# A change to a kernel

A Trainium2 kernel in raw Bass. Each change is traced through the code before it is run; then its result is given, and at the end why.

## The inputs

From the reference program:

~~~python
kernel_name = 'mk_cond_resid_d4_seqx_r4_5d671f'
~~~

The reference program's inputs, by name, type and shape:

~~~text
x: float32 [128, 64, 1024]
cond_128: float32 [128, 128]
fside_S_0: float32 [64]
L0_cond_weight: float32 [64, 16, 9]
L0_cond_c_weight: float32 [64, 128]
L1_cond_W0: float32 [128, 128]
L1_cond_b0: float32 [128]
L1_cond_W1: float32 [128, 128]
L1_cond_b1: float32 [128]
L1_cond_W2: float32 [128, 8]
L1_cond_b2: float32 [8]
L1_cond_weight: float32 [8, 64, 64, 1]
L1_cond_bias_k: float32 [8, 64]
L2_cond_W0: float32 [128, 128]
L2_cond_b0: float32 [128]
L2_cond_W1: float32 [128, 128]
L2_cond_b1: float32 [128]
L2_cond_W2: float32 [128, 8]
L2_cond_b2: float32 [8]
L2_cond_weight: float32 [8, 64, 64, 1]
L2_cond_bias_k: float32 [8, 64]
L3_cond_W0: float32 [128, 128]
L3_cond_b0: float32 [128]
L3_cond_W1: float32 [128, 128]
L3_cond_b1: float32 [128]
L3_cond_W2: float32 [128, 8]
L3_cond_b2: float32 [8]
L3_cond_weight: float32 [8, 64, 64, 1]
L3_cond_bias_k: float32 [8, 64]
~~~

## The kernel

This version passes the check below.

~~~python
from contextlib import ExitStack
import numpy as np
import concourse.bass as bass
from concourse import mybir
F32 = mybir.dt.float32
F32R = mybir.dt.float32r
ALU = mybir.AluOpType
ACT = mybir.ActivationFunctionType
AX_X = mybir.AxisListType.X
B, C, L = 128, 64, 1024
G, CG = 4, 16
TAPS, PAD = 9, 4
PH = 8
J = L // PH
QP = PH // 2
JX = J + 1
S = 4
NQ = B // S
PR = S // 2
D = 128
K = 8
KR = K + 1
PARTS = 3
NL = 3
N = S * J
NH = C // 2
NG = 4
TG = NH // NG
NTAB = NL * TG
BIAS_TURNS = (6, 13)
BIAS_PRODUCTS = (2, 9, 15)
CONV_AFTER = {5: (0, 0), 6: (0, 1), 7: (0, 2), 8: (0, 3), 11: (1, 0), 12: (1, 1), 14: (1, 2), 15: (1, 3), 19: (2, 0), 21: (2, 1)}
SPLIT_AT = {2: 1, 11: 2, 18: 3}
POOL_LOW = (1, 2)
ACT_ALONE = (0, 1)
DVE_ALONE = (2, 3)
YHIGH_AT = 17
YLOW_AT = 19
RS = 4
CH = 4
CW = NH * 2 * C // CH
NET = dict(cond=B, w0=NL * D, b01=2 * NL, cw=C, fcol=1, w1=NL * D, w2=NL * K)
FIRST = NET["cond"] + NET["w0"] + NET["b01"]
KEPT = dict(ident=128, parity=2)
ROW = dict(frow=C, b2=NL * K)
TOEP = dict(toep=2 * G * 128, eye_tap=2 * 128)
def columns(tile, widths):
    out, at = {}, 0
    for name, n in widths.items():
        out[name] = tile[:, at:at + n]
        at += n
    return out
def cond_resid_kernel(nc, x_h, net_h, kept_h, row_h, toep_h, mixrow_h, mats_h, out_h):
    with ExitStack() as ctx:
        def sb(name, shape, dt=F32):
            return ctx.enter_context(nc.sbuf_tensor(name, shape, dt))
        def sem(name):
            return ctx.enter_context(nc.semaphore(name))
        bank = [ctx.enter_context(nc.psum_tensor(f"bank{i}", [128, 512], F32)) for i in range(8)]
        conv_ps, mix_ps = bank[0:4], bank[4:6]
        pair_ps, comp_ps = bank[6], bank[7]
        hid1_bank, hid2_bank = (bank[4], bank[6], bank[7]), bank[1:4]
        t_bank = (bank[4], bank[6], bank[7], bank[2], bank[3])
        TB = len(t_bank)
        table = [sb(f"table{n}", [128, B // 2, C]) for n in range(NL)]
        early = columns(table[2][:].rearrange("p b c -> p (b c)"), dict(net=sum(NET.values()), mixrow=NL * K * C))
        net = early["net"]
        mixrow = early["mixrow"][0:C + 1].rearrange("p (n m) -> p n m", n=NL)
        kept = sb("kept", [128, sum(KEPT.values())])
        row = sb("row", [1, sum(ROW.values())])
        part = columns(net, NET)
        cond, cw = part["cond"], part["cw"]
        ident, parity = columns(kept, KEPT).values()
        w0, w1, w2 = (part[n].rearrange("p (n m) -> p n m", n=NL) for n in ("w0", "w1", "w2"))
        b01 = part["b01"].rearrange("p (t n) -> p t n", t=2)
        fcol = part["fcol"][0:C, :]
        frow, b2 = columns(row, ROW).values()
        toep_hi = sb("toep_hi", [128, 2, G, 128], F32R)
        toep_lo = sb("toep_lo", [128, 2, G, 128], F32R)
        ybuf = sb("ybuf", [128, 2, 3, S * QP * J], F32R)
        mrow = ybuf[:, 1, 1:3].rearrange("p t f -> p (t f)")
        ones = sb("ones", [1, B])
        top = sb("top", [B, NL])
        expo = sb("expo", [B, NL, K])
        total = sb("total", [B, NL])
        recip = sb("recip", [B, NL])
        att = sb("att", [B, NL, K])
        mix_f = sb("mix_f", [128, S * G, 2, CG])
        att_pad = mix_f[:].rearrange("b a r o -> b (a r o)")[:, 0:NL * (128 + RS * KR)].bitcast(F32R)
        att_parts = att_pad.rearrange("b (n z) -> b n z", n=NL)[:, :, 0:RS * KR].rearrange(
            "b n (k t) -> b n k t", t=RS)
        att_t = sb("att_t", [128, NL, B], F32R)
        vrow = sb("vrow", [B, C])
        vcol = sb("vcol", [C + 1, B])
        vdup = sb("vdup", [B, G, 2, CG])
        beta = sb("beta", [128, B])
        x_sb = sb("x_sb", [128, 2, G, S, JX])
        x_hi = sb("x_hi", [128, 2, G, S, JX], F32R)
        x_lo = sb("x_lo", [128, 2, G, S, JX], F32R)
        conv_sb = sb("conv_sb", [128, 2, G, N])
        out_sb = sb("out_sb", [128, 2, S, QP * J])
        y_sb, y_hi, y_lo = (ybuf[:, :, t].rearrange("p r (h s j) -> p r h s j", h=QP, s=S) for t in range(3))
        y_sb = y_sb.bitcast(F32)
        mats = x_sb[:, 1].rearrange("p g s j -> p (g s j)")[:, 0:CW]
        mats_hi = conv_sb[:, 1].rearrange("p g n -> p (g n)")[:, 0:CW].bitcast(F32R)
        mats_lo = out_sb[:, 0].rearrange("p s n -> p (s n)")[:, 0:CW].bitcast(F32R)
        vadd = out_sb[:, 0].rearrange("p s n -> p (s n)")[:, CW:CW + C]
        second = columns(out_sb[:, 1].rearrange("p s n -> p (s n)"), dict(TOEP, hid1=NL * B, hid2=NL * B))
        toep, eye_tap = second["toep"], second["eye_tap"]
        toep_all = out_sb[:, 1].rearrange("p s n -> p (s n)")[:, 0:sum(TOEP.values())]
        hid1, hid2 = (second[n].rearrange("p (n b) -> p n b", n=NL) for n in ("hid1", "hid2"))
        a1_pair = sb("a1_pair", [128, 2, PR, C])
        a2_diag = sb("a2_diag", [128, 2, PR, 2 * C])
        a3_diag = sb("a3_diag", [128, 2, PR, 2 * C])
        a21_dup = sb("a21_dup", [128, 2, PR, 2, CG, G])
        mix_hi = sb("mix_hi", [128, 2, S, 128], F32R)
        mix_lo = sb("mix_lo", [128, 2, S, 128], F32R)
        net0_in, net_in, kept_in, toep_in, mats_in, mixrow_in, tab_in = (
            sem(n) for n in ("net0_in", "net_in", "kept_in", "toep_in", "mats_in", "mixrow_in", "tab_in"))
        mrow_zero = sem("mrow_zero")
        mats_hi_set, mats_lo_set, parts_zero, parts_set = (
            sem(n) for n in ("mats_hi_set", "mats_lo_set", "parts_zero", "parts_set"))
        x_in = [sem("x_in0"), sem("x_in1")]
        stored = [sem("stored0"), sem("stored1")]
        ones_set, toep_set, zeros_set = sem("ones_set"), sem("toep_set"), sem("zeros_set")
        hid1_ps, hid1_set, hid2_ps, hid2_set = sem("hid1_ps"), sem("hid1_set"), sem("hid2_ps"), sem("hid2_set")
        c0_ps, c0_set = sem("c0_ps"), sem("c0_set")
        logit_ps, centred, exp_set, att_set = sem("logit_ps"), sem("centred"), sem("exp_set"), sem("att_set")
        softmax_chain, bias_chain = sem("softmax_chain"), sem("bias_chain")
        att_t_ps, att_t_set = sem("att_t_ps"), sem("att_t_set")
        prod_ps, vrow_set, vcol_ps, vcol_set = sem("prod_ps"), sem("vrow_set"), sem("vcol_ps"), sem("vcol_set")
        tab_ps, tab_act, tab_dve = sem("tab_ps"), sem("tab_act"), sem("tab_dve")
        toep_hi_set, toep_lo_set = sem("toep_hi_set"), sem("toep_lo_set")
        xhi_set, xlo_set, conv_done, conv_out = (sem(n) for n in ("xhi_set", "xlo_set", "conv_done", "conv_out"))
        moved = [sem("moved0"), sem("moved1")]
        yhi_set, ylo_set, a3_in = sem("yhi_set"), sem("ylo_set"), sem("a3_in")
        pair_in, a21_ps, a21_set, comp_done = sem("pair_in"), sem("a21_ps"), sem("a21_set"), sem("comp_done")
        mixf_set, mixhi_set, mixlo_set = sem("mixf_set"), sem("mixhi_set"), sem("mixlo_set")
        mix_done, out_act, out_dve = sem("mix_done"), sem("out_act"), sem("out_dve")
        def act_halves(t):
            return () if t in DVE_ALONE else (0, 1) if t in ACT_ALONE else (0,)
        def dve_halves(t):
            return () if t in ACT_ALONE else (0, 1) if t in DVE_ALONE else (1,)
        def act_banks(t):
            return sum(bool(act_halves(u)) for u in range(t))
        def dve_banks(t):
            return sum(bool(dve_halves(u)) for u in range(t))
        PEEL = 4
        def wait(eng, s, value):
            if not isinstance(value, int) or value > 0:
                eng.wait_ge(s, value)
        block = ctx.enter_context(nc.Block())
        @block.sync
        def _(sp):
            def load(q, par):
                sp.dma_start(x_sb[:, par].rearrange("p g s j -> p (g s j)"),
                             x_h[bass.ds(q * 128, 128), :]).then_inc(x_in[par], 16)
            def store(q, par):
                sp.wait_ge(out_dve, q + 1)
                sp.wait_ge(out_act, 3 * q + 3)
                sp.dma_start(out_h[bass.ds(q * 128, 128), :],
                             out_sb[:, par].rearrange("p s n -> p (s n)")).then_inc(stored[par], 16)
            def move(q, par, g):
                if g == 0:
                    wait(sp, ylo_set, q - 1)
                sp.wait_ge(conv_out, 4 * q + g + 1)
                sp.dma_start(y_sb[g::G, par].rearrange("p h s j -> p h (s j)"),
                             conv_sb[:, par, g, :]).then_inc(moved[par], 16)
            sp.dma_start(net[:, 0:FIRST], net_h[:, 0:FIRST]).then_inc(net0_in, 16)
            sp.dma_start(net[:, FIRST:], net_h[:, FIRST:]).then_inc(net_in, 16)
            sp.dma_start(row[:], row_h).then_inc(net_in, 16)
            sp.dma_start(mats, mats_h).then_inc(mats_in, 16)
            sp.dma_start(kept[:], kept_h).then_inc(kept_in, 16)
            sp.dma_start(toep_all, toep_h).then_inc(toep_in, 16)
            load(0, 0)
            sp.wait_ge(mrow_zero, 2)
            for i, (src, ready) in enumerate(((mats_hi, mats_hi_set), (mats_hi, mats_hi_set), (mats_lo, mats_lo_set))):
                sp.wait_ge(ready, 1)
                sp.dma_start(mrow[i::RS].rearrange("k (c n) -> k c n", c=CH).bitcast(F32),
                             src.bitcast(F32)).then_inc(tab_in, 16)
            sp.dma_start(mixrow, mixrow_h).then_inc(mixrow_in, 16)
            load(1, 1)
            sp.wait_ge(xhi_set, 1)
            sp.wait_ge(xlo_set, 1)
            load(2, 0)
            sp.wait_ge(tab_in, 16 * PARTS)
            for g in range(G):
                move(0, 0, g)
            def step(q, par):
                if not isinstance(q, int) or q + 2 < NQ:
                    sp.wait_ge(xhi_set, q + 1)
                    sp.wait_ge(xlo_set, q + 1)
                    load(q + 2, par)
                move(q, par, 0)
                if not isinstance(q, int) or q >= 3:
                    store(q - 3, 1 - par)
                for g in range(1, G):
                    move(q, par, g)
            for q in range(1, PEEL):
                step(q, q % 2)
            with sp.Fori(PEEL // 2, NQ // 2 - 1) as it:
                step(2 * it, 0)
                step(2 * it + 1, 1)
            step(NQ - 2, 0)
            step(NQ - 1, 1)
            for q in range(NQ - 3, NQ - 1):
                store(q, q % 2)
            for h in range(2):
                sp.wait_ge(out_act, 3 * (NQ - 1) + h + 1)
                sp.wait_ge(out_dve, NQ + h)
                rows = slice((NQ - 1) * 128, NQ * 128)
                sp.dma_start(out_h[rows, h * 2 * QP * J:(h + 1) * 2 * QP * J],
                             out_sb[:, 1, 2 * h:2 * h + 2].rearrange("p s n -> p (s n)")).then_inc(stored[1], 16)
            sp.wait_ge(stored[0], 16 * (NQ // 2))
            sp.wait_ge(stored[1], 16 * (NQ // 2 + 1))
        @block.gpsimd
        def _(pool):
            nc.gpsimd.memset(ones[:], 1.0).then_inc(ones_set, 1)
            nc.gpsimd.memset(vcol[:], 1.0).then_inc(ones_set, 1)
            nc.gpsimd.memset(mrow[:, 2 * CW:].bitcast(F32), 0.0).then_inc(mrow_zero, 1)
            nc.gpsimd.memset(att_pad.bitcast(F32), 0.0).then_inc(parts_zero, 1)
            pool.wait_ge(parts_zero, 1)
            nc.gpsimd.memset(att_parts[:, :, K:KR, 0:PARTS:2].bitcast(F32), 1.0).then_inc(parts_zero, 1)
            nc.gpsimd.memset(a2_diag[:], 0.0).then_inc(zeros_set, 1)
            nc.gpsimd.memset(a3_diag[:], 0.0).then_inc(zeros_set, 1)
            pool.wait_ge(zeros_set, 2)
            pool.wait_ge(toep_in, 16)
            taps = toep.rearrange("p (d g m) -> p d g m", d=2, g=G)
            eyes = eye_tap.rearrange("p (d o m) -> p d o m", d=2, o=1)
            nc.gpsimd.tensor_tensor(taps, taps, eyes.to_broadcast([128, 2, G, 128]), ALU.add).then_inc(toep_set, 1)
            def lower_mats(q, par):
                wait(pool, a21_ps, q - 1)
                wait(pool, a3_in, 2 * q if not isinstance(q, int) or q > 1 else 0)
                here = bass.ds(PR * q, PR)
                wait(pool, pair_in, 3 * q)
                nc.gpsimd.tensor_copy(a1_pair[:, par], table[0][:, here, :]).then_inc(pair_in, 1)
                for h in range(2):
                    rows = slice(C * h, C * h + C)
                    pool.wait_ge(pair_in, 3 * q + h + 1)
                    nc.gpsimd.tensor_copy(a2_diag[rows, par, :, C * h:C * h + C],
                                          table[1][rows, here, :]).then_inc(pair_in, 1)
            def upper_mats(q, par):
                wait(pool, comp_done, q - 1)
                pool.wait_ge(pair_in, 3 * q + 3)
                here = bass.ds(PR * q, PR)
                for h in range(2):
                    rows = slice(C * h, C * h + C)
                    wait(pool, a3_in, 2 * q + h)
                    nc.gpsimd.tensor_copy(a3_diag[rows, par, :, C * h:C * h + C],
                                          table[2][rows, here, :]).then_inc(a3_in, 1)
            def tables_full(t):
                pool.wait_ge(tab_act, act_banks(t))
                pool.wait_ge(tab_dve, dve_banks(t))
            for q in POOL_LOW:
                par = q % 2
                pool.wait_ge(xhi_set, q + 1)
                wait(pool, conv_done, 4 * q - 4)
                pool.wait_ge(xlo_set, q)
                nc.gpsimd.tensor_tensor(x_lo[:, par].rearrange("p g s j -> p (g s j)"),
                                        x_sb[:, par].rearrange("p g s j -> p (g s j)"),
                                        x_hi[:, par].rearrange("p g s j -> p (g s j)").bitcast(F32),
                                        ALU.subtract).then_inc(xlo_set, 1)
            tables_full(2 * TG)
            lower_mats(0, 0)
            lower_mats(1, 1)
            pool.wait_ge(pair_in, 6)
            tables_full(NTAB)
            upper_mats(0, 0)
            upper_mats(1, 1)
            def step(q, par):
                lower_mats(q, par)
                upper_mats(q, par)
            for q in range(2, PEEL):
                step(q, q % 2)
            with pool.Fori(PEEL // 2, NQ // 2) as it:
                step(2 * it, 0)
                step(2 * it + 1, 1)
        @block.tensor
        def _(pe):
            mm = nc.tensor.matmul
            def conv(q, par, g, banks=G):
                if g == 0:
                    pe.wait_ge(xhi_set, q + 1)
                    pe.wait_ge(xlo_set, q + 1)
                wait(pe, conv_out, 4 * q + g + 1 - banks)
                o = conv_ps[g % banks][:, :].rearrange("p (s j) -> p s j", s=S)
                for i, (w, v) in enumerate(((toep_hi, x_hi), (toep_lo, x_hi), (toep_hi, x_lo))):
                    for d in range(2):
                        last = mm(o, w[:, d, g, :], v[:, par, g, :, d:d + J], start=i + d == 0, stop=i + d == 3)
                last.then_inc(conv_done, 1)
            def compose_lower(q, par):
                pe.wait_ge(pair_in, 3 * q + 3)
                wait(pe, a21_set, 2 * q)
                for pr in range(PR):
                    last = mm(pair_ps[:, C * pr:C * pr + C], a2_diag[:, par, pr, :], a1_pair[:, par, pr, :],
                              start=True, stop=True)
                last.then_inc(a21_ps, 1)
            def compose_upper(q, par):
                pe.wait_ge(a21_set, 2 * q + 2)
                pe.wait_ge(a3_in, 2 * q + 2)
                wait(pe, mixf_set, 2 * q)
                for pr in range(PR):
                    last = mm(comp_ps[:, 128 * pr:128 * pr + 128],
                              a21_dup[:, par, pr].rearrange("p r i g -> p (r i g)"), a3_diag[:, par, pr, :],
                              start=True, stop=True)
                last.then_inc(comp_done, 1)
            def mix(q, par, s):
                if s == 0:
                    pe.wait_ge(yhi_set, q + 1)
                    pe.wait_ge(ylo_set, q + 1)
                    pe.wait_ge(mixlo_set, q + 1)
                if isinstance(q, int) and q == NQ - 1 and s == S // 2:
                    pe.wait_ge(yhi_set, NQ + 1)
                    pe.wait_ge(ylo_set, NQ + 1)
                if s == 3:
                    pe.wait_ge(out_dve, q + 1)
                else:
                    wait(pe, out_act, 3 * q + s - 1)
                m_hi, m_lo = mix_hi[:, par, s, :], mix_lo[:, par, s, :]
                v_hi, v_lo = y_hi[:, par, :, s, :], y_lo[:, par, :, s, :]
                o = mix_ps[s % 2][:, :].rearrange("p (h j) -> p h j", h=QP)
                mm(o, m_hi, v_hi, start=True, stop=False)
                mm(o, m_lo, v_hi, start=False, stop=False)
                mm(o, m_hi, v_lo, start=False, stop=True).then_inc(mix_done, 1)
            pe.wait_ge(net0_in, 16)
            for n in range(NL):
                mm(hid1_bank[n][:, 0:B], w0[:, n, :], cond, start=True, stop=True).then_inc(hid1_ps, 1)
            pe.wait_ge(net_in, 32)
            for n in range(NL):
                pe.wait_ge(hid1_set, n + 1)
                mm(hid2_bank[n][:, 0:B], w1[:, n, :], hid1[:, n, :], start=True, stop=True).then_inc(hid2_ps, 1)
            pe.wait_ge(ones_set, 2)
            logits = bank[4][:, 0:NL * K]
            mm(logits, ones[:], b2, start=True, stop=False)
            for n in range(NL):
                pe.wait_ge(hid2_set, n + 1)
                mm(logits[:, K * n:K * n + K], hid2[:, n, :], w2[:, n, :], start=False,
                   stop=n == NL - 1).then_inc(logit_ps, 1)
            mm(bank[5][:, 0:C], cond, cw, start=True, stop=False)
            mm(bank[5][:, 0:C], ones[:], frow, start=False, stop=True).then_inc(c0_ps, 1)
            mm(bank[6][0:C, 0:B], cw, cond, start=True, stop=True).then_inc(c0_ps, 1)
            def bias_products(n):
                if n == 0:
                    pe.wait_ge(mixrow_in, 16)
                    pe.wait_ge(c0_set, 2)
                else:
                    pe.wait_ge(vcol_set, n)
                mm(bank[5][:, :], vcol[:], mixrow[:, n, :], start=True, stop=True).then_inc(prod_ps, 1)
            def bias_turn(n):
                pe.wait_ge(vrow_set, n + 1)
                nc.tensor.transpose(bank[5][0:C, 0:B], vrow[:], ident).then_inc(vcol_ps, 1)
            pe.wait_ge(parts_set, 2)
            pe.wait_ge(kept_in, 16)
            for n in range(NL):
                last = nc.tensor.transpose(bank[7][:, B * n:B * n + B], att_pad[:, 128 * n:128 * n + 128].bitcast(F32),
                                           ident)
            last.then_inc(att_t_ps, 1)
            pe.wait_ge(att_t_set, 1)
            pe.wait_ge(tab_in, 16 * PARTS)
            pe.wait_ge(c0_set, 2)
            for t in range(NTAB):
                n, c = divmod(t, TG)
                if t >= TB:
                    pe.wait_ge(tab_act, act_banks(t - TB + 1))
                    pe.wait_ge(tab_dve, dve_banks(t - TB + 1))
                for i in range(NG):
                    at = 2 * C * (NG * c + i)
                    last = mm(t_bank[t % TB][:, B * i:B * i + B], mrow[:, at:at + 2 * C], att_t[:, n, :],
                              start=True, stop=True)
                last.then_inc(tab_ps, 1)
                if t in CONV_AFTER:
                    q, g = CONV_AFTER[t]
                    if (q, g) == (0, 0):
                        pe.wait_ge(toep_hi_set, 1)
                        pe.wait_ge(toep_lo_set, 1)
                    conv(q, q % 2, g, banks=2)
                if t in BIAS_PRODUCTS:
                    bias_products(BIAS_PRODUCTS.index(t))
                if t in BIAS_TURNS:
                    bias_turn(BIAS_TURNS.index(t))
            pe.wait_ge(vrow_set, NL)
            nc.tensor.transpose(bank[5][:, 0:B], vdup[:].rearrange("b g r o -> b (g r o)"),
                                ident).then_inc(vcol_ps, 1)
            conv(2, 0, 2, banks=2)
            pe.wait_ge(tab_act, act_banks(NTAB))
            pe.wait_ge(tab_dve, dve_banks(NTAB))
            compose_lower(0, 0)
            conv(2, 0, 3, banks=2)
            compose_upper(0, 0)
            compose_lower(1, 1)
            pe.wait_ge(conv_out, 12)
            conv(3, 1, 0)
            mix(0, 0, 0)
            pe.wait_ge(vcol_set, NL)
            mix(0, 0, 1)
            compose_upper(1, 1)
            mix(0, 0, 2)
            mix(0, 0, 3)
            conv(3, 1, 1)
            def step(q, par, done=0):
                for g in range(G):
                    if g >= done:
                        conv(q, par, g)
                    if g == 0:
                        compose_lower(q - 1, 1 - par)
                    mix(q - 2, par, g)
                    if g == 1:
                        compose_upper(q - 1, 1 - par)
            step(3, 1, done=2)
            with pe.Fori(PEEL // 2, NQ // 2) as it:
                step(2 * it, 0)
                step(2 * it + 1, 1)
            compose_lower(NQ - 1, 1)
            for s in range(S // 2):
                mix(NQ - 2, 0, s)
            compose_upper(NQ - 1, 1)
            for s in range(S // 2, S):
                mix(NQ - 2, 0, s)
            for s in range(S):
                mix(NQ - 1, 1, s)
        @block.scalar
        def _(act):
            def x_high(q, it, par):
                act.wait_ge(x_in[par], 16 * it + 16)
                wait(act, conv_done, 4 * q - 4)
                nc.scalar.activation(x_hi[:, par].rearrange("p g s j -> p (g s j)"),
                                     x_sb[:, par].rearrange("p g s j -> p (g s j)"), ACT.Copy).then_inc(xhi_set, 1)
            def conv_copy(q, it, par, g, banks=G):
                act.wait_ge(conv_done, 4 * q + g + 1)
                if g == 0:
                    wait(act, moved[par], 16 * G * it)
                nc.scalar.activation(conv_sb[:, par, g, :], conv_ps[g % banks][:, :], ACT.Copy).then_inc(conv_out, 1)
            def y_high(q, it, par):
                act.wait_ge(moved[par], 16 * G * it + 16 * G)
                if par == 1:
                    act.wait_ge(tab_ps, NTAB)
                nc.scalar.activation(y_hi[:, par].rearrange("p h s j -> p (h s j)"),
                                     y_sb[:, par].rearrange("p h s j -> p (h s j)"), ACT.Copy).then_inc(yhi_set, 1)
            def a21_copy(q, par):
                act.wait_ge(a21_ps, q + 1)
                wait(act, comp_done, q - 1)
                for pr in range(PR):
                    src = pair_ps[:, C * pr:C * pr + C].rearrange("p (o g i) -> p o i g", g=G, o=1)
                    nc.scalar.activation(a21_dup[:, par, pr], src.to_broadcast([128, 2, CG, G]),
                                         ACT.Copy).then_inc(a21_set, 1)
            def mix_high(q, par):
                act.wait_ge(mixf_set, 2 * q + 2)
                nc.scalar.activation(mix_hi[:, par].rearrange("p s n -> p (s n)"),
                                     mix_f[:].rearrange("p a r o -> p (a r o)"), ACT.Copy).then_inc(mixhi_set, 1)
            def finish(q, it, par, s):
                act.wait_ge(mix_done, 4 * q + s + 1)
                if s == 0:
                    wait(act, stored[par], 16 * it)
                nc.scalar.activation(out_sb[:, par, s, :], mix_ps[s % 2][:, :], ACT.Identity,
                                     bias=beta[:, bass.ds(S * q + s, 1)]).then_inc(out_act, 1)
            for n in range(NL):
                act.wait_ge(hid1_ps, n + 1)
                if n == 0:
                    act.wait_ge(net0_in, 16)
                nc.scalar.activation(hid1[:, n, :], hid1_bank[n][:, 0:B], ACT.Gelu,
                                     bias=b01[:, 0, n:n + 1]).then_inc(hid1_set, 1)
            for n in range(NL):
                act.wait_ge(hid2_ps, n + 1)
                nc.scalar.activation(hid2[:, n, :], hid2_bank[n][:, 0:B], ACT.Gelu,
                                     bias=b01[:, 1, n:n + 1]).then_inc(hid2_set, 1)
            act.wait_ge(centred, 1)
            nc.scalar.activation(expo[:], expo[:], ACT.Exp).then_inc(exp_set, 1)
            act.wait_ge(toep_set, 1)
            nc.scalar.activation(toep_hi[:].rearrange("p d g m -> p (d g m)"), toep,
                                 ACT.Copy).then_inc(toep_hi_set, 1)
            x_high(0, 0, 0)
            def table_bank(t):
                n, c = divmod(t, TG)
                act.wait_ge(tab_ps, t + 1)
                for half in act_halves(t):
                    src = t_bank[t % TB][C * half:C * half + C, :].rearrange("m (i p h) -> m p i h", i=NG, h=2)
                    at = NH * half + NG * c
                    for h in range(2):
                        last = nc.scalar.activation(table[n][C * h:C * h + C, :, at:at + NG],
                                                    src[:, :, :, h], ACT.Copy)
                    if half == act_halves(t)[-1]:
                        last.then_inc(tab_act, 1)
            for t in range(NTAB):
                table_bank(t)
                if t - 1 in CONV_AFTER:
                    q, g = CONV_AFTER[t - 1]
                    conv_copy(q, q // 2, q % 2, g, banks=2)
                if t == YHIGH_AT:
                    y_high(0, 0, 0)
                if t in SPLIT_AT:
                    q = SPLIT_AT[t]
                    x_high(q, q // 2, q % 2)
                if t - 1 in BIAS_TURNS:
                    act.wait_ge(vcol_ps, BIAS_TURNS.index(t - 1) + 1)
                    nc.scalar.activation(vcol[0:C, :], bank[5][0:C, 0:B], ACT.Copy).then_inc(vcol_set, 1)
            conv_copy(2, 1, 0, 2, banks=2)
            a21_copy(0, 0)
            y_high(1, 0, 1)
            conv_copy(2, 1, 0, 3, banks=2)
            act.wait_ge(vcol_ps, NL)
            nc.scalar.activation(beta[:], bank[5][:, 0:B], ACT.Copy).then_inc(vcol_set, 1)
            a21_copy(1, 1)
            mix_high(0, 0)
            conv_copy(3, 1, 1, 0)
            act.wait_ge(vcol_set, NL)
            finish(0, 0, 0, 0)
            x_high(4, 2, 0)
            mix_high(1, 1)
            finish(0, 0, 0, 2)
            def step(q, it, par, it_next, done=0):
                if not done and (not isinstance(q, int) or q + 1 < NQ):
                    x_high(q + 1, it_next, 1 - par)
                finish(q - 3, 0, 1 - par, 3)
                if not done:
                    conv_copy(q, it, par, 0)
                a21_copy(q - 1, 1 - par)
                finish(q - 2, it - 1, par, 0)
                conv_copy(q, it, par, 1)
                conv_copy(q, it, par, 2)
                mix_high(q - 1, 1 - par)
                finish(q - 2, it - 1, par, 2)
                conv_copy(q, it, par, 3)
            step(3, 1, 1, 2, done=1)
            with act.Fori(PEEL // 2, NQ // 2 - 1) as it:
                step(2 * it, it, 0, it)
                step(2 * it + 1, it, 1, it + 1)
            step(NQ - 2, NQ // 2 - 1, 0, NQ // 2 - 1)
            step(NQ - 1, NQ // 2 - 1, 1, NQ // 2)
            finish(NQ - 3, 0, 1, 3)
            a21_copy(NQ - 1, 1)
            finish(NQ - 2, NQ // 2 - 1, 0, 0)
            mix_high(NQ - 1, 1)
            act.wait_ge(moved[1], 16 * G * (NQ // 2))
            act.wait_ge(mix_done, 4 * (NQ - 2))
            for h in range(2):
                nc.scalar.activation(y_hi[:, 1, :, 2 * h:2 * h + 2, :], y_sb[:, 1, :, 2 * h:2 * h + 2, :],
                                     ACT.Copy).then_inc(yhi_set, 1)
            finish(NQ - 2, NQ // 2 - 1, 0, 2)
            finish(NQ - 2, NQ // 2 - 1, 0, 3)
            finish(NQ - 1, NQ // 2 - 1, 1, 0)
            finish(NQ - 1, NQ // 2 - 1, 1, 2)
        @block.vector
        def _(dve):
            def x_low(q, par):
                dve.wait_ge(xhi_set, q + 1)
                wait(dve, conv_done, 4 * q - 4)
                nc.vector.tensor_tensor(x_lo[:, par].rearrange("p g s j -> p (g s j)"),
                                        x_sb[:, par].rearrange("p g s j -> p (g s j)"),
                                        x_hi[:, par].rearrange("p g s j -> p (g s j)").bitcast(F32),
                                        ALU.subtract).then_inc(xlo_set, 1)
            def y_high(q, it, par):
                dve.wait_ge(moved[par], 16 * G * it + 16 * G)
                wait(dve, mix_done, 4 * q - 4)
                v, hi = (t[:, par].rearrange("p h s j -> p (h s j)") for t in (y_sb, y_hi))
                nc.vector.tensor_copy(hi, v).then_inc(yhi_set, 1)
            def y_low(q, par):
                dve.wait_ge(yhi_set, q + 1)
                v, hi, lo = (t[:, par].rearrange("p h s j -> p (h s j)") for t in (y_sb, y_hi, y_lo))
                nc.vector.tensor_tensor(lo, v, hi.bitcast(F32), ALU.subtract).then_inc(ylo_set, 1)
            def mix_full(q):
                dve.wait_ge(comp_done, q + 1)
                src = comp_ps[:, 0:S * C].rearrange("p (a o) -> p a o", o=CG)
                for r in range(2):
                    nc.vector.tensor_scalar(mix_f[:, :, r, :], src, parity[:, r:r + 1], None,
                                            ALU.mult).then_inc(mixf_set, 1)
            def mix_low(q, par):
                dve.wait_ge(mixhi_set, q + 1)
                nc.vector.tensor_tensor(mix_lo[:, par].rearrange("p s n -> p (s n)"),
                                        mix_f[:].rearrange("p a r o -> p (a r o)"),
                                        mix_hi[:, par].rearrange("p s n -> p (s n)").bitcast(F32),
                                        ALU.subtract).then_inc(mixlo_set, 1)
            def finish(q, it, par, s):
                dve.wait_ge(mix_done, 4 * q + s + 1)
                if s == 1:
                    wait(dve, stored[par], 16 * it)
                nc.vector.tensor_scalar(out_sb[:, par, s, :], mix_ps[s % 2][:, :],
                                        beta[:, bass.ds(S * q + s, 1)], None, ALU.add).then_inc(out_dve, 1)
            def bias_sum(n):
                dve.wait_ge(prod_ps, n + 1)
                if n == 0:
                    dve.wait_ge(c0_set, 2)
                terms = mix_f[:].rearrange("b g r i -> b (g r i)").rearrange("b (k c) -> b k c", k=K)
                nc.vector.tensor_tensor(terms, bank[5][:, :].rearrange("b (k c) -> b k c", k=K),
                                        att[:, n, :].unsqueeze(2).to_broadcast([B, K, C]),
                                        ALU.mult).then_inc(bias_chain, 1)
                dve.wait_ge(bias_chain, 3 * n + 1)
                nc.vector.tensor_reduce(vadd, terms.rearrange("b k c -> b c k"), AX_X,
                                        ALU.add).then_inc(bias_chain, 1)
                dve.wait_ge(bias_chain, 3 * n + 2)
                nc.vector.tensor_tensor(vrow[:], vrow[:], vadd, ALU.add).then_inc(bias_chain, 1)
                dve.wait_ge(bias_chain, 3 * n + 3)
                if n < NL - 1:
                    nc.vector.tensor_copy(top[:, 0:1], vrow[:, 0:1]).then_inc(vrow_set, 1)
                else:
                    src = vrow[:].rearrange("b (g o i) -> b g o i", g=G, o=1)
                    nc.vector.tensor_copy(vdup[:], src.to_broadcast([B, G, 2, CG])).then_inc(vrow_set, 1)
            nc.vector.memset(mrow[:, 0:2 * CW].bitcast(F32), 0.0).then_inc(mrow_zero, 1)
            dve.wait_ge(mats_in, 16)
            nc.vector.tensor_copy(mats_hi, mats).then_inc(mats_hi_set, 1)
            dve.wait_ge(mats_hi_set, 1)
            nc.vector.tensor_tensor(mats_lo, mats, mats_hi.bitcast(F32), ALU.subtract).then_inc(mats_lo_set, 1)
            logits = bank[4][:, 0:NL * K].rearrange("b (n k) -> b n k", n=NL)
            dve.wait_ge(logit_ps, NL)
            nc.vector.tensor_reduce(top[:], logits, AX_X, ALU.max).then_inc(softmax_chain, 1)
            dve.wait_ge(softmax_chain, 1)
            nc.vector.tensor_tensor(expo[:], logits, top[:].unsqueeze(2).to_broadcast([B, NL, K]),
                                    ALU.subtract).then_inc(centred, 1)
            dve.wait_ge(exp_set, 1)
            nc.vector.tensor_reduce(total[:], expo[:], AX_X, ALU.add).then_inc(softmax_chain, 1)
            dve.wait_ge(softmax_chain, 2)
            nc.vector.reciprocal(recip[:], total[:]).then_inc(softmax_chain, 1)
            dve.wait_ge(softmax_chain, 3)
            nc.vector.tensor_tensor(att[:], expo[:], recip[:].unsqueeze(2).to_broadcast([B, NL, K]),
                                    ALU.mult).then_inc(att_set, 1)
            dve.wait_ge(parts_zero, 2)
            dve.wait_ge(att_set, 1)
            twice = att[:].unsqueeze(3).to_broadcast([B, NL, K, 2])
            high = att_parts[:, :, 0:K, 0:PARTS:2]
            nc.vector.tensor_copy(high, twice).then_inc(parts_set, 1)
            dve.wait_ge(parts_set, 1)
            nc.vector.tensor_tensor(att_parts[:, :, 0:K, 1], att[:], high[:, :, :, 0].bitcast(F32),
                                    ALU.subtract).then_inc(parts_set, 1)
            dve.wait_ge(c0_ps, 2)
            nc.vector.tensor_copy(vrow[:], bank[5][:, 0:C]).then_inc(c0_set, 1)
            dve.wait_ge(ones_set, 2)
            nc.vector.tensor_scalar(vcol[0:C, :], bank[6][0:C, 0:B], fcol, None, ALU.add).then_inc(c0_set, 1)
            dve.wait_ge(att_t_ps, 1)
            nc.vector.tensor_copy(att_t[:], bank[7][:, 0:NL * B].rearrange("k (n b) -> k n b", n=NL)).then_inc(att_t_set, 1)
            dve.wait_ge(toep_hi_set, 1)
            nc.vector.tensor_tensor(toep_lo[:].rearrange("p d g m -> p (d g m)"), toep,
                                    toep_hi[:].rearrange("p d g m -> p (d g m)").bitcast(F32),
                                    ALU.subtract).then_inc(toep_lo_set, 1)
            x_low(0, 0)
            def table_bank(t):
                n, c = divmod(t, TG)
                dve.wait_ge(tab_ps, t + 1)
                for half in dve_halves(t):
                    src = t_bank[t % TB][C * half:C * half + C, :].rearrange("m (i p h) -> m p i h", i=NG, h=2)
                    at = NH * half + NG * c
                    for h in range(2):
                        last = nc.vector.tensor_copy(table[n][C * h:C * h + C, :, at:at + NG], src[:, :, :, h])
                    if half == dve_halves(t)[-1]:
                        last.then_inc(tab_dve, 1)
            for t in range(NTAB):
                table_bank(t)
                q = SPLIT_AT.get(t - 1)
                if q is not None and q not in POOL_LOW:
                    dve.wait_ge(xlo_set, q)
                    x_low(q, q % 2)
                if t - 1 in BIAS_PRODUCTS:
                    bias_sum(BIAS_PRODUCTS.index(t - 1))
                if t == YLOW_AT:
                    y_low(0, 0)
            mix_full(0)
            mix_low(0, 0)
            y_low(1, 1)
            dve.wait_ge(vcol_set, NL)
            finish(0, 0, 0, 1)
            mix_full(1)
            mix_low(1, 1)
            dve.wait_ge(xlo_set, 4)
            def step(q, it, par, it_prev):
                if not isinstance(q, int) or q + 1 < NQ:
                    x_low(q + 1, 1 - par)
                y_high(q - 1, it_prev, 1 - par)
                finish(q - 2, it - 1, par, 1)
                mix_full(q - 1)
                y_low(q - 1, 1 - par)
                mix_low(q - 1, 1 - par)
            step(3, 1, 1, 1)
            with dve.Fori(PEEL // 2, NQ // 2 - 1) as it:
                step(2 * it, it, 0, it - 1)
                step(2 * it + 1, it, 1, it)
            step(NQ - 2, NQ // 2 - 1, 0, NQ // 2 - 2)
            step(NQ - 1, NQ // 2 - 1, 1, NQ // 2 - 1)
            mix_full(NQ - 1)
            mix_low(NQ - 1, 1)
            finish(NQ - 2, NQ // 2 - 1, 0, 1)
            for h in range(2):
                dve.wait_ge(yhi_set, NQ + h)
                half = (slice(None), 1, slice(None), slice(2 * h, 2 * h + 2))
                nc.vector.tensor_tensor(y_lo[half], y_sb[half], y_hi[half].bitcast(F32),
                                        ALU.subtract).then_inc(ylo_set, 1)
            finish(NQ - 1, NQ // 2 - 1, 1, 1)
            finish(NQ - 1, NQ // 2 - 1, 1, 3)
def toeplitz(weight):
    w = weight.reshape(G, CG, CG, TAPS)
    out = np.zeros((CG, PH, 2, G, 2, CG, QP), weight.dtype)
    for p in range(PH):
        for n in range(PH):
            for d in range(2):
                tap = p + PH * d - n
                if 0 <= tap < TAPS:
                    out[:, p, d, :, n % 2, :, n // 2] = w[:, :, :, tap].transpose(2, 0, 1)
    return out.reshape(128, 2, G, 128)
def kernel(**inputs):
    import concourse.bacc as bacc
    from concourse.bass_utils import run_bass_kernel_spmd
    a = {k: np.asarray(v) for k, v in inputs.items()}
    f = np.float32
    mixes = [f"L{n}_cond_" for n in (1, 2, 3)]
    x = np.pad(a["x"], ((0, 0), (0, 0), (PAD, PH - PAD)))
    x = x.reshape(NQ, S, G, CG, JX, PH).transpose(0, 3, 5, 2, 1, 4).reshape(NQ * 128, G * S * JX)
    eye_tap = np.zeros((CG, PH, 2, 2, CG, QP), f)
    for c in range(CG):
        for n in range(PH):
            d, p = divmod(n + PAD, PH)
            eye_tap[c, p, d, n % 2, c, n // 2] = 1
    parity = np.zeros((2, CG, G, 2), f)
    parity[0, :, :, 0] = 1
    parity[1, :, :, 1] = 1
    eye = np.eye(C, dtype=f)
    def table_rows(w, m_is_out):
        w = np.concatenate([w, eye[None]])
        w = w if m_is_out else w.transpose(0, 2, 1)
        return w.reshape(KR, C, 2, NH).transpose(0, 3, 2, 1)
    def pack(parts, widths):
        parts = [np.asarray(parts[n]).reshape(-1, w) for n, w in widths.items()]
        rows = max(len(p) for p in parts)
        return np.concatenate([np.pad(p, ((0, rows - len(p)), (0, 0))) for p in parts], 1)
    ws = [a[p + "weight"].reshape(K, C, C) for p in mixes]
    net = {
        "cond": a["cond_128"].T,
        "w0": np.stack([a[p + "W0"] for p in mixes], 1),
        "w1": np.stack([a[p + "W1"] for p in mixes], 1),
        "w2": np.stack([a[p + "W2"] for p in mixes], 1),
        "b01": np.stack([np.stack([a[p + b] for p in mixes], 1) for b in ("b0", "b1")], 1),
        "cw": a["L0_cond_c_weight"].T,
        "fcol": a["fside_S_0"],
    }
    biask = np.stack([a[p + "bias_k"].reshape(K * C) for p in mixes])
    arrays = {
        "x": x,
        "net": pack(net, NET),
        "kept": pack({"ident": np.eye(128, dtype=f), "parity": parity.reshape(128, 2)}, KEPT),
        "row": pack({"frow": a["fside_S_0"], "b2": np.concatenate([a[p + "b2"] for p in mixes])}, ROW),
        "toep": pack({"toep": toeplitz(a["L0_cond_weight"]), "eye_tap": eye_tap}, TOEP),
        "mixrow": np.concatenate([np.stack([w.transpose(2, 0, 1).reshape(C, K * C) for w in ws], 1),
                                  biask[None]]),
        "mats": np.pad(np.stack([table_rows(w, n == 0) for n, w in enumerate(ws)]).reshape(NL * KR, CH * CW),
                       ((0, 128 // RS - NL * KR), (0, 0))).reshape(128, CW),
    }
    nc = bacc.Bacc("TRN2", target_bir_lowering=False, num_devices=1)
    sent, args = {}, []
    for name, v in arrays.items():
        v = np.ascontiguousarray(v)
        sent[f"in_{name}"] = v
        args.append(nc.dram_tensor(f"in_{name}", v.shape, mybir.dt.from_np(v.dtype), kind="ExternalInput").ap())
    args.append(nc.dram_tensor("out", (NQ * 128, S * QP * J), F32, kind="ExternalOutput").ap())
    cond_resid_kernel(nc, *args)
    got = run_bass_kernel_spmd(nc, [sent], core_ids=[0]).results[0]["out"]
    return got.reshape(NQ, G, 2, CG, S, QP, J).transpose(0, 4, 1, 3, 6, 5, 2).reshape(B, C, L)
~~~

## The check

Each version is built for the chip and then run in the instruction-level simulator with its race detector on. The run must end, and the outputs must be finite and agree with the reference within bounds. A version can fail by a data race, a semaphore race, a deadlock, NaN or inf, wrong values, a read of memory that it has not written, or a refusal by the build. The simulator fills memory that was never written with NaN and refuses most reads of bytes that still belong to an earlier tile.

## Change 1, to the kernel above

~~~diff
--- before.py
+++ after.py
@@ -59,6 +59,12 @@
         bank = [ctx.enter_context(nc.psum_tensor(f"bank{i}", [128, 512], F32)) for i in range(8)]
         conv_ps, mix_ps = bank[0:4], bank[4:6]
         pair_ps, comp_ps = bank[6], bank[7]
+        def mix_bank(q, s):
+            if isinstance(q, int) and q == NQ - 2:
+                return conv_ps[s]
+            if isinstance(q, int) and q == NQ - 1:
+                return (mix_ps[0], mix_ps[1], pair_ps, comp_ps)[s]
+            return mix_ps[s % 2]
         hid1_bank, hid2_bank = (bank[4], bank[6], bank[7]), bank[1:4]
         t_bank = (bank[4], bank[6], bank[7], bank[2], bank[3])
         TB = len(t_bank)
@@ -134,6 +140,7 @@
         xhi_set, xlo_set, conv_done, conv_out = (sem(n) for n in ("xhi_set", "xlo_set", "conv_done", "conv_out"))
         moved = [sem("moved0"), sem("moved1")]
         yhi_set, ylo_set, a3_in = sem("yhi_set"), sem("ylo_set"), sem("a3_in")
+        yhi_first = sem("yhi_first")
         pair_in, a21_ps, a21_set, comp_done = sem("pair_in"), sem("a21_ps"), sem("a21_set"), sem("comp_done")
         mixf_set, mixhi_set, mixlo_set = sem("mixf_set"), sem("mixhi_set"), sem("mixlo_set")
         mix_done, out_act, out_dve = sem("mix_done"), sem("out_act"), sem("out_dve")
@@ -203,16 +210,22 @@
                 step(2 * it + 1, 1)
             step(NQ - 2, 0)
             step(NQ - 1, 1)
-            for q in range(NQ - 3, NQ - 1):
-                store(q, q % 2)
-            for h in range(2):
-                sp.wait_ge(out_act, 3 * (NQ - 1) + h + 1)
-                sp.wait_ge(out_dve, NQ + h)
-                rows = slice((NQ - 1) * 128, NQ * 128)
-                sp.dma_start(out_h[rows, h * 2 * QP * J:(h + 1) * 2 * QP * J],
-                             out_sb[:, 1, 2 * h:2 * h + 2].rearrange("p s n -> p (s n)")).then_inc(stored[1], 16)
-            sp.wait_ge(stored[0], 16 * (NQ // 2))
-            sp.wait_ge(stored[1], 16 * (NQ // 2 + 1))
+            store(NQ - 3, 1)
+            def store_part(q, par, s):
+                if s % 2 == 0:
+                    sp.wait_ge(out_act, 3 * q + s // 2 + 1)
+                elif s == 3 and q < NQ - 1:
+                    sp.wait_ge(out_act, 3 * q + 3)
+                else:
+                    sp.wait_ge(out_dve, q + 1 + s // 2)
+                rows = slice(q * 128, q * 128 + 128)
+                sp.dma_start(out_h[rows, s * QP * J:(s + 1) * QP * J], out_sb[:, par, s]).then_inc(stored[par], 16)
+            for s in (0, 2, 3, 1):
+                store_part(NQ - 2, 0, s)
+            for s in range(S):
+                store_part(NQ - 1, 1, s)
+            sp.wait_ge(stored[0], 16 * (NQ // 2 - 1 + S))
+            sp.wait_ge(stored[1], 16 * (NQ // 2 - 1 + S))
         @block.gpsimd
         def _(pool):
             nc.gpsimd.memset(ones[:], 1.0).then_inc(ones_set, 1)
@@ -306,19 +319,25 @@
                 last.then_inc(comp_done, 1)
             def mix(q, par, s):
                 if s == 0:
-                    pe.wait_ge(yhi_set, q + 1)
+                    pe.wait_ge(*((yhi_first, 1) if isinstance(q, int) and q == NQ - 1 else (yhi_set, q + 1)))
                     pe.wait_ge(ylo_set, q + 1)
                     pe.wait_ge(mixlo_set, q + 1)
                 if isinstance(q, int) and q == NQ - 1 and s == S // 2:
-                    pe.wait_ge(yhi_set, NQ + 1)
+                    pe.wait_ge(yhi_set, NQ)
                     pe.wait_ge(ylo_set, NQ + 1)
-                if s == 3:
+                if isinstance(q, int) and q == NQ - 2:
+                    pe.wait_ge(conv_out, 4 * (NQ - 1) + s + 1)
+                elif isinstance(q, int) and q == NQ - 1 and s < 2:
+                    pe.wait_ge(out_act, 3 * (NQ - 3) + s + 2)
+                elif isinstance(q, int) and q == NQ - 1:
+                    pe.wait_ge(*((a21_set, 2 * NQ) if s == 2 else (mixf_set, 2 * NQ)))
+                elif s == 3:
                     pe.wait_ge(out_dve, q + 1)
                 else:
                     wait(pe, out_act, 3 * q + s - 1)
                 m_hi, m_lo = mix_hi[:, par, s, :], mix_lo[:, par, s, :]
                 v_hi, v_lo = y_hi[:, par, :, s, :], y_lo[:, par, :, s, :]
-                o = mix_ps[s % 2][:, :].rearrange("p (h j) -> p h j", h=QP)
+                o = mix_bank(q, s)[:, :].rearrange("p (h j) -> p h j", h=QP)
                 mm(o, m_hi, v_hi, start=True, stop=False)
                 mm(o, m_lo, v_hi, start=False, stop=False)
                 mm(o, m_hi, v_lo, start=False, stop=True).then_inc(mix_done, 1)
@@ -407,14 +426,22 @@
                     if g == 1:
                         compose_upper(q - 1, 1 - par)
             step(3, 1, done=2)
-            with pe.Fori(PEEL // 2, NQ // 2) as it:
+            with pe.Fori(PEEL // 2, NQ // 2 - 1) as it:
                 step(2 * it, 0)
                 step(2 * it + 1, 1)
+            step(NQ - 2, 0)
+            conv(NQ - 1, 1, 0)
+            compose_lower(NQ - 2, 0)
+            conv(NQ - 1, 1, 1)
+            compose_upper(NQ - 2, 0)
+            conv(NQ - 1, 1, 2)
             compose_lower(NQ - 1, 1)
-            for s in range(S // 2):
-                mix(NQ - 2, 0, s)
+            conv(NQ - 1, 1, 3)
+            mix(NQ - 3, 1, 0)
             compose_upper(NQ - 1, 1)
-            for s in range(S // 2, S):
+            for s in range(1, S):
+                mix(NQ - 3, 1, s)
+            for s in range(S):
                 mix(NQ - 2, 0, s)
             for s in range(S):
                 mix(NQ - 1, 1, s)
@@ -451,7 +478,7 @@
                 act.wait_ge(mix_done, 4 * q + s + 1)
                 if s == 0:
                     wait(act, stored[par], 16 * it)
-                nc.scalar.activation(out_sb[:, par, s, :], mix_ps[s % 2][:, :], ACT.Identity,
+                nc.scalar.activation(out_sb[:, par, s, :], mix_bank(q, s)[:, :], ACT.Identity,
                                      bias=beta[:, bass.ds(S * q + s, 1)]).then_inc(out_act, 1)
             for n in range(NL):
                 act.wait_ge(hid1_ps, n + 1)
@@ -525,16 +552,22 @@
                 step(2 * it, it, 0, it)
                 step(2 * it + 1, it, 1, it + 1)
             step(NQ - 2, NQ // 2 - 1, 0, NQ // 2 - 1)
-            step(NQ - 1, NQ // 2 - 1, 1, NQ // 2)
-            finish(NQ - 3, 0, 1, 3)
+            finish(NQ - 4, 0, 0, 3)
+            conv_copy(NQ - 1, NQ // 2 - 1, 1, 0)
+            a21_copy(NQ - 2, 0)
+            conv_copy(NQ - 1, NQ // 2 - 1, 1, 1)
+            mix_high(NQ - 2, 0)
+            conv_copy(NQ - 1, NQ // 2 - 1, 1, 2)
             a21_copy(NQ - 1, 1)
+            conv_copy(NQ - 1, NQ // 2 - 1, 1, 3)
+            finish(NQ - 3, NQ // 2 - 2, 1, 0)
+            finish(NQ - 3, NQ // 2 - 2, 1, 2)
+            act.wait_ge(mix_done, 4 * (NQ - 2))
+            mix_high(NQ - 1, 1)
+            finish(NQ - 3, NQ // 2 - 2, 1, 3)
+            act.wait_ge(moved[1], 16 * G * (NQ // 2))
+            nc.scalar.activation(y_hi[:, 1, :, S // 2:, :], y_sb[:, 1, :, S // 2:, :], ACT.Copy).then_inc(yhi_set, 1)
             finish(NQ - 2, NQ // 2 - 1, 0, 0)
-            mix_high(NQ - 1, 1)
-            act.wait_ge(moved[1], 16 * G * (NQ // 2))
-            act.wait_ge(mix_done, 4 * (NQ - 2))
-            for h in range(2):
-                nc.scalar.activation(y_hi[:, 1, :, 2 * h:2 * h + 2, :], y_sb[:, 1, :, 2 * h:2 * h + 2, :],
-                                     ACT.Copy).then_inc(yhi_set, 1)
             finish(NQ - 2, NQ // 2 - 1, 0, 2)
             finish(NQ - 2, NQ // 2 - 1, 0, 3)
             finish(NQ - 1, NQ // 2 - 1, 1, 0)
@@ -573,7 +606,7 @@
                 dve.wait_ge(mix_done, 4 * q + s + 1)
                 if s == 1:
                     wait(dve, stored[par], 16 * it)
-                nc.vector.tensor_scalar(out_sb[:, par, s, :], mix_ps[s % 2][:, :],
+                nc.vector.tensor_scalar(out_sb[:, par, s, :], mix_bank(q, s)[:, :],
                                         beta[:, bass.ds(S * q + s, 1)], None, ALU.add).then_inc(out_dve, 1)
             def bias_sum(n):
                 dve.wait_ge(prod_ps, n + 1)
@@ -672,15 +705,25 @@
                 step(2 * it, it, 0, it - 1)
                 step(2 * it + 1, it, 1, it)
             step(NQ - 2, NQ // 2 - 1, 0, NQ // 2 - 2)
-            step(NQ - 1, NQ // 2 - 1, 1, NQ // 2 - 1)
+            y_high(NQ - 2, NQ // 2 - 1, 0)
+            dve.wait_ge(mixlo_set, NQ - 2)
+            mix_full(NQ - 2)
+            y_low(NQ - 2, 0)
+            mix_low(NQ - 2, 0)
+            dve.wait_ge(mixlo_set, NQ - 1)
             mix_full(NQ - 1)
-            mix_low(NQ - 1, 1)
-            finish(NQ - 2, NQ // 2 - 1, 0, 1)
-            for h in range(2):
-                dve.wait_ge(yhi_set, NQ + h)
+            finish(NQ - 3, NQ // 2 - 2, 1, 1)
+            def y_low_half(h):
+                dve.wait_ge(*((yhi_first, 1) if h == 0 else (yhi_set, NQ)))
                 half = (slice(None), 1, slice(None), slice(2 * h, 2 * h + 2))
                 nc.vector.tensor_tensor(y_lo[half], y_sb[half], y_hi[half].bitcast(F32),
                                         ALU.subtract).then_inc(ylo_set, 1)
+            mix_low(NQ - 1, 1)
+            dve.wait_ge(moved[1], 16 * G * (NQ // 2))
+            nc.vector.tensor_copy(y_hi[:, 1, :, 0:S // 2, :], y_sb[:, 1, :, 0:S // 2, :]).then_inc(yhi_first, 1)
+            y_low_half(0)
+            y_low_half(1)
+            finish(NQ - 2, NQ // 2 - 1, 0, 1)
             finish(NQ - 1, NQ // 2 - 1, 1, 1)
             finish(NQ - 1, NQ // 2 - 1, 1, 3)
 def toeplitz(weight):
~~~

### Trace

Constants: NQ = 32, so the tail covers q = 28 to 31. Parity is q % 2.

1. Hunks in order.
- `mix_bank(q, s)`: q = 30 uses banks 0-3, q = 31 uses banks 4, 5, 6, 7, and every other q (loop registers included) uses banks 4 and 5.
- New semaphore `yhi_first`.
- Sync: store(29), then quarter stores of q = 30 and 31; final waits 16*(16-1+4).
- `mix`: new waits for q = 30 and 31, output through `mix_bank`.
- Tensor: loop ends at q = 29, step(30) is peeled, then a reordered tail.
- `finish` on both engines reads `mix_bank`.
- Scalar: step(31) unrolled, with `mix_high(31)` moved and a single y_hi second half.
- Vector: step(31) unrolled, with `mixlo_set` waits, and the first y_hi half moved here.

2. Do the tails still perform every piece of work once?
- Tensor: step(30) gives conv(30), lower/upper(29) and mix(28). The tail gives conv(31,0..3), lower/upper(30), lower/upper(31), and mix(29), mix(30), mix(31).
- Scalar: step(30) gives x_high(31), finish(27,3), conv_copy(30), a21_copy(29), finish(28,0), mix_high(29) and finish(28,2). After it come finish(28,3), conv_copy(31,0..3), a21_copy(30) and (31), mix_high(30) and (31), the y_hi second half of 31, and the finishes of 29, 30 and 31.
- Vector: step(30) gives x_low(31), y_high(29), mix_full/low(29), y_low(29) and finish(28,1). The tail gives y_high(30), mix_full/low(30) and (31), y_low(30), the first y_hi half and both y_lo halves of 31, and finish(29,1), (30,1), (31,1), (31,3).

Nothing is lost or doubled.

3. Output banks against earlier readers. `out_act` runs: finish(28,0) = 85, (28,2) = 86, (28,3) = 87, (29,0) = 88, (29,2) = 89, (29,3) = 90, (30,*) = 91-93, (31,0) = 94, (31,2) = 95.
- mix(29,0) waits 86, mix(29,1) 87, mix(29,2) 88, and mix(29,3) waits `out_dve` 30, which is finish(29,1). All are right.
- mix(30,s) writes bank s after `conv_out` 125+s, which is conv_copy(31,s), the last reader of that bank.
- mix(31,0) waits 3*29+2 = 89, the last read of bank 4. mix(31,1) waits 90, the last read of bank 5; the vector read there was already passed by mix(29,3).
- mix(31,2) writes bank 6 after `a21_set` 64, which both copies of a21_copy(31) must meet. mix(31,3) writes bank 7 after `mixf_set` 64, both halves of mix_full(31).

The PSUM page of the Trainium skill makes two engines in one bank × quadrant an error. Each such pair here has its wait.

4. The readers use the same mapping. `finish(NQ - 2, ...)` and `finish(NQ - 1, ...)` pass Python ints, so they select the same banks as the mixes. In the loops q is a register and never 30 or 31, and bank s % 2 follows.

5. Can mix_f be overwritten too early? The old step put finish(q-2,1) between mix_low(q-2) and mix_full(q-1), and its `mix_done` implied `mixlo_set`. The new tail lacks that, and the Vector page says the DRAIN is not a same-engine data fence.
- Before mix_full(30) stands `dve.wait_ge(mixlo_set, NQ - 2)`, 30, which is mix_low(29).
- Before mix_full(31) stands 31, which is mix_low(30).

The scalar reads mix_high(29) and mix_high(30) precede through `mixhi_set` inside those mix_lows.

6. mix_hi and mix_lo against older mixes.
- mix_high(30) writes parity 0, read by mix(28); finish(28,3) ahead of it on the same engine waited `mix_done` 116.
- mix_low(30) is behind y_high(30), which waited 116.
- mix_high(31) writes parity 1, read by mix(29); the line before is `act.wait_ge(mix_done, 4 * (NQ - 2))`, 120.
- mix_low(31) waits `mixhi_set` 32 and so inherits 120.

7. Does the vector copy into y_hi parity 1, s 0-1, race with mix(29)? It has only `dve.wait_ge(moved[1], 16 * G * (NQ // 2))` directly before it, and no `mix_done`. However, mix_low(31) ahead of it waited `mixhi_set` 32, raised by mix_high(31), which was issued after `mix_done` reached 120. That chain orders the copy after every read by mix(29), and the same chain covers both y_lo halves. The scalar half has 120 directly. The two engines write disjoint s ranges, and both read y_sb only after 1024 on `moved[1]`, all sixteen groups of four moves.

8. Is `yhi_set` ambiguous now? Its increments are y_high(0..30) = 31, then the scalar half = 32. The scalar half follows mix_high(31), which needs `mixf_set` 64, thus mix_full(31), which follows y_low(30), which waited `yhi_set` 31. So number 31 is always y_high(30). mix(30,0) waits 31; mix(31,2) and `y_low_half(1)` wait 32. The first half has its own `yhi_first`, taken by mix(31,0) and `y_low_half(0)`. `ylo_set` is 31 after q = 30, then 32 and 33, matching the waits NQ and NQ + 1.

9. Does any cycle form?
- Tensor conv(31,0) needs `conv_out` 121. lower(30) needs `a21_set` 60. upper(30) needs a21_copy(30), which on scalar follows only conv_copy(31,0); it also needs mix_full(29).
- mix_high(30) blocks scalar until mix_full(30), which needs upper(30) and y_high(30). y_high(30) needs moves of 30 (`conv_out` 124) and `mix_done` 116. None of these waits on later scalar work.
- lower(31) needs `a21_set` 62. conv(31,2) and conv(31,3) need 123 and 124. upper(31) needs a21_copy(31), behind conv_copy(31,2), and mixf 62.
- mix_full(31) needs upper(31), which precedes mix(29,1). finish(29,1) after it needs mix(29,1), which needs `out_act` 87 only. mix(29,3) then proceeds, `mix_done` reaches 120, scalar goes on to mix_high(31), and vector to mix_low(31).
- Moves of 31 sit behind store(28), needing `out_act` 87 and `out_dve` 29, both early.

Every wait has a producer ahead of it, so the order is acyclic.

10. Stores. store(29) waits 90 and `out_dve` 30. For q = 30, s = 0, 2, 3 wait `out_act` 91, 92, 93 and s = 1 waits `out_dve` 31. For q = 31, s = 0 and 2 wait 94 and 95, while s = 1 and 3 wait `out_dve` 32 and 33. All agree with the finishes.
- `stored[0]`: fifteen whole stores (0..28) plus four = 19; the wait is 16*19. `stored[1]` is the same with 1..29.
- finish(30,0) and finish(30,1) wait 240. Could a quarter store fill that count early? The first quarter is issued only after finish(30,0), which itself passed 240, so the fifteen stores had already landed. Parity 1 runs likewise. finish(29,*) waits 224, fourteen stores (1..27).
- Slices are [128, 512] on both sides, and disjoint in DRAM.

11. Legality. The copy into y_hi is fp32 to F32R in SBUF on the vector engine, as `y_high` already does, with the slice shape the scalar engine used. One more semaphore leaves the sum under the 256 on the core, of which some are reserved.

12. Weighing. No fault was found. The riskiest access is the vector write of y_hi parity 1 without its own `mix_done` wait; it is closed by `dve.wait_ge(mixhi_set, q + 1)` in mix_low(31) together with the scalar wait for 120. The forecast is a pass.

Verdict before the run: it passes the check (chance of passing: 92 in 100).

### Result

The version passed the check.

## Why change 1 passed

A near version failed with a data race:

~~~text
RaceCondition: Single-core race (core 0)
WRITE(mix_hi) without proper synchronization with prior op READ(mix_hi) which is PE instruction #1368, but this WRITE is only synchronized with PE instructions through #1365.
Prior Instruction I-1095 :  PE Matmult out=[dt.float32@bank5_set:[[512, 128], [1, 512]]] in=[dt.float32r@ybuf_set+10368:[[12288, 128], [512, 4], [1, 128]], dt.float32r@mix_hi_set+640:[[1024, 128], [1, 128]]] start_tensor_calc=False stop_tensor_calc=True tile_size=(128, 128) tile_position=(0, 0)  update:S[mix_done]++1
[cut]
~~~

From that version to this one (the hunks that bear on the fault; 3 others are left out):

~~~diff
--- before.py
+++ after.py
@@ -561,14 +562,10 @@
             conv_copy(NQ - 1, NQ // 2 - 1, 1, 3)
             finish(NQ - 3, NQ // 2 - 2, 1, 0)
+            finish(NQ - 3, NQ // 2 - 2, 1, 2)
+            act.wait_ge(mix_done, 4 * (NQ - 2))
             mix_high(NQ - 1, 1)
-            finish(NQ - 3, NQ // 2 - 2, 1, 2)
             finish(NQ - 3, NQ // 2 - 2, 1, 3)
             act.wait_ge(moved[1], 16 * G * (NQ // 2))
-            act.wait_ge(mix_done, 4 * (NQ - 2))
-            def y_high_half(h):
-                nc.scalar.activation(y_hi[:, 1, :, 2 * h:2 * h + 2, :], y_sb[:, 1, :, 2 * h:2 * h + 2, :],
-                                     ACT.Copy).then_inc(yhi_set, 1)
-            y_high_half(0)
-            y_high_half(1)
+            nc.scalar.activation(y_hi[:, 1, :, S // 2:, :], y_sb[:, 1, :, S // 2:, :], ACT.Copy).then_inc(yhi_set, 1)
             finish(NQ - 2, NQ // 2 - 1, 0, 0)
             finish(NQ - 2, NQ // 2 - 1, 0, 2)
~~~

The weak place is the write of `mix_hi` parity 1 by `mix_high(NQ - 1, 1)`. Among its readers are the matmuls of mix(29, s), which the new tail issues late. `mix_high` itself waits only on `mixf_set`, which reaches back through `comp_done` to compose_upper(31); the printed tail issues that before mix(29,1), so it covers mix(29,0) at most. In this version `act.wait_ge(mix_done, 4 * (NQ - 2))` stands directly before it: 120 means mix(0) to mix(29) have each finished four times.

Of the `mix_done` waits for q = 29, the near version had only that of `finish(NQ - 3, NQ // 2 - 2, 1, 0)` ahead of that write, for 4*29 + 1 = 117, the first mix of q = 29. The message fits: the read at `mix_hi_set+640` is parity 1 (512) plus s = 1 (128), in bank5, with `mix_done` as its update. The write was synchronized through #1365 but not #1368, three matmuls later, one mix. The near version had the 120 wait after `mix_high`, too late for it.

The rule comes from the code's counts and the message: a write must be ordered after the last reader, here by the wait for `mix_done` 120. The old tail met it because finish(29,3), which waits 120, came before `mix_high(NQ - 1, 1)`. By reading (not run separately), the same wait reaches `mix_low(NQ - 1, 1)` through `mixhi_set`.

On a chip. No chip run of this version is shown, and a pass in the simulator leaves that open.

The trace in hindsight. The forecast was right. Step 6 decided it by placing 120 before `mix_high(31)`; step 7 carried the same chain to the y_hi copy.

Step 9 has two false phrases, neither changing its end. "which on scalar follows only conv_copy(31,0)": finish(28,3) also stands ahead of a21_copy(30), waiting `mix_done` 116. "Moves of 31 sit behind store(28)": the g = 0 move is issued before that store; only g = 1 to 3 follow it.

The other counts recompute: `out_act` 85 to 95, `conv_out` 125+s, `yhi_set` 31 and 32, `stored` 240 and 16*19. The pass settles the doubts about cycles, early quarter stores and bank reuse for the simulator only.

To carry over. When a software-pipelined tail is reordered, recount for each moved write of a double-buffered operand whether a wait ahead of it covers the last matmul that reads that parity, not just the first (117 against 120 here).
